# A change to a kernel

A Trainium2 kernel in raw Bass. Each change is traced through the code before it is run; then its result is given, and at the end why.

## The inputs

From the reference program:

~~~python
kernel_name = 'mk_adj_ffn_d1_adj_r2_4bbfe2'
~~~

The reference program's inputs, by name, type and shape:

~~~text
x: float32 [16, 512, 128]
adj: float32 [16, 512, 512]
L0_gnn_gamma: float32 [128]
L0_gnn_beta: float32 [128]
L0_gnn_W_self: float32 [128, 128]
L0_gnn_W_neigh: float32 [128, 128]
L0_ffn_Wg: float32 [128, 8]
L0_ffn_bg: float32 [8]
L0_ffn_bias: float32 [8]
L0_ffn_W1: float32 [8, 128, 256]
L0_ffn_b1: float32 [8, 256]
L0_ffn_W2: float32 [8, 256, 128]
L0_ffn_b2: float32 [8, 128]
~~~

## The kernel

This version passes the check below. Parts that the changes do not touch are left out, as marked.

~~~python
from contextlib import ExitStack
import concourse.bass as bass
from concourse import mybir
F32 = mybir.dt.float32
BF16 = mybir.dt.bfloat16
F16 = mybir.dt.float16
I32 = mybir.dt.int32
ALU = mybir.AluOpType
ACT = mybir.ActivationFunctionType
AX_X = mybir.AxisListType.X
RMAX = bass.bass_isa.ReduceOp.max
P = 128
EPS = 1e-5
def gnn_moe_kernel(nc, x, adj, gamma, beta, w_self, w_neigh, w_gate, b_gate, bias_gate, w1, b1, w2, b2, out):
    B, N, D = x.shape
    E, _, H = w1.shape
    T = N // P
    HC = H // P
    TOKENS = B * N
    PAIRS = [(a, b) for a in range(E) for b in range(a + 1, E)]
    NPAIR = len(PAIRS)
    REGION = TOKENS + P
    DUMMY = NPAIR * REGION
    FULL = TOKENS // P
    TILES = FULL + NPAIR
    LEAD, REST, WA, TOKEN = D, D + D // 2, 2 * D, 2 * D + 2
    ROW = 2 * D + 4
    BOUND = 40.0
    SKIPPED = 1 << 20
    RING, HEAD = 12, 8
    PAYS = 3
    assert N == T * P == 512 and D == P and E == 8 and B % 2 == 0 and HC == 2
    sorted_rows = nc.dram_tensor("sorted_rows", (DUMMY + P, ROW), F32, kind="Internal").ap()
# ... lines 34 to 36 left out
    with ExitStack() as ctx:
        def sb(name, shape, dt=F32):
            return ctx.enter_context(nc.sbuf_tensor(name, shape, dt))
        def pair_of(name, shape, dt=F32):
            return [sb(f"{name}{i}", shape, dt) for i in range(2)]
        def bank(name):
            return ctx.enter_context(nc.psum_tensor(name, [P, 512], F32))
        def sem(name):
            return ctx.enter_context(nc.semaphore(name))
        def sem2(name):
            return [sem(f"{name}{i}") for i in range(2)]
# ... lines 48 to 50 left out
        before = sb("before", [P, P], BF16)
# ... lines 52 to 91 left out
        inv12 = sb("inv12", [P, 1])
# ... lines 93 to 115 left out
        pay = [sb(f"pay{i}", [P, T, ROW]) for i in range(PAYS)]
# ... lines 117 to 119 left out
        norm2 = pair_of("norm2", [P, 2, T])
        x2 = pair_of("x2", [P, T, D])
        x1_t = pair_of("x1_t", [P, T * P])
        lo8 = pair_of("lo8", [P, T, E])
# ... lines 124 to 168 left out
        def parts_of(row):
            return row[..., LEAD:WA].bitcast(F16)
# ... lines 171 to 187 left out
        pre_ready, abs_ready, xo_ready, ln_ready = sem("pre_ready"), sem("abs_ready"), sem("xo_ready"), sem("ln_ready")
        x1_ready, var2_ready, y2_ready, x2_ready = sem("x1_ready"), sem("var2_ready"), sem("y2_ready"), sem("x2_ready")
        x1_t_made, x1_t_ready = sem("x1_t_made"), sem("x1_t_ready")
        logits_made, logits_read, gap_ready, e_ready = (
            sem("logits_made"), sem("logits_read"), sem("gap_ready"), sem("e_ready"))
        pick_ready, rank_made, slot_ready = sem("pick_ready"), sem("rank_made"), sem("slot_ready")
        pay_ready, norm2_ready, token_ready = sem("pay_ready"), sem("norm2_ready"), sem("token_ready")
        counted, gnn_folds_made, gate_fold_made = sem("counted"), sem("gnn_folds_made"), sem("gate_fold_made")
        stat_steps, norm_steps, degree_steps = sem("stat_steps"), sem("norm_steps"), sem("degree_steps")
# ... lines 197 to 203 left out
        t_made, xt_ready = sem("t_made"), sem("xt_ready")
        lead_ready, split_ready, ident_made = sem("lead_ready"), sem("split_ready"), sem("ident_made")
        h_made, hh_ready, hl_ready = sem("h_made"), sem("hh_ready"), sem("hl_ready")
        y_made, ya_ready, yo_ready = sem("y_made"), sem("ya_ready"), sem("yo_ready")
        class Item:
            def __init__(self, n):
                self.n, self.par, self.turn = n, n % 2, n // 2
                self.ring, self.lap = n % PAYS, n // PAYS
        def pipeline(count, stages, step, between=None):
            def at(i):
                return Item(i) if 0 <= i < count else None
            for i in range(count + stages - 1):
                step(*[at(i - j) for j in range(stages)])
                if between:
                    between(i)
        def after(eng, signal, value):
            if not isinstance(value, int) or value > 0:
                eng.wait_ge(signal, value)
        class Steps:
            def __init__(self, eng, own, n, per):
                self.eng, self.own, self.base, self.per, self.n = eng, own, n * per, per, 0
            def then(self, ins):
                self.n += 1
                assert self.n <= self.per
                ins.then_inc(self.own, 1)
                value = self.base + self.n
                yield
                self.eng.wait_ge(self.own, value)
            def close(self):
                assert self.n == self.per, (self.n, self.per)
        def weave(*chains):
            chains = [c for c in chains if c]
            while chains:
                for c in list(chains):
                    if next(c, chains) is chains:
                        chains.remove(c)
        def in_turn(*chains):
            for c in chains:
                if c:
                    yield from c
        def each(ap, n):
            return ap.unsqueeze(2).broadcast_to([P, T, n])
        def per_tile(ap, n):
            return ap.unsqueeze(1).broadcast_to([P, T, n])
        def adj_loads(g):
            return g.turn + g.par
        U = 4
        ACT_PARTS = 3
        POOL_BLANK, POOL_ALL = 5, 23
        DVE_SHIFT, DVE_FOLD, DVE_PEAK, DVE_SCALE, DVE_ALL = 5, 7, 8, 22, 26
        class Tile:
            def __init__(self, i, turn=0):
                self.n, self.par = turn * RING + i, i % 2
                self.slot, self.lap = i % RING, turn + i // RING
                self.out, self.out_lap = i % U, turn * (RING // U) + i // U
        def tile_pipeline(eng, stages, step):
            def at(i):
                return Tile(i) if 0 <= i < TILES else None
            assert (TILES - HEAD) % RING == 0 and HEAD >= U + stages - 1 and HEAD % U == 0 and RING % U == 0
            for i in range(HEAD):
                step(*[at(i - j) for j in range(stages)])
# ... lines 265 to 269 left out
        def expert_numbers(eng, g, lo, hi):
            _, numbers = nc.values_load_multi_w_load_instructions(
                table[0:1, bass.ds(g.n, 1), 1 + lo:1 + hi], engines=[eng.engine], min_val=0, max_val=E - 1,
                skip_runtime_bounds_check_because="the table was made with numbers of experts alone")
            return numbers
        FOLDS = 4
# ... lines 276 to 278 left out
        def _(sp_e):
            def load_graph(g):
                after(sp_e, u_ready, g.n - 1)
                sp_e.dma_start(x_s[g.par][:], x_v[g.n]).then_inc(x_in[g.par], 16)
                after(sp_e, adj_t_made, T * (g.n - 1))
                after(sp_e, deg_ready, g.n - 1)
                if g.n == 0:
                    for t in range(T):
                        sp_e.dma_start(adj_s[0][:, t, :], adj_v[0][:, t, :]).then_inc(adj_first[t], 16)
                else:
                    sp_e.dma_start(adj_s[g.par][:], adj_v[g.n]).then_inc(adj_in[g.par], 16)
            def load_again(g):
                after(sp_e, xo_ready, g.n - 1)
                sp_e.dma_start(xr_s[g.par][:], x_v[g.n]).then_inc(xr_in[g.par], 16)
            def load(g0, g1, g2, g3):
                if g0:
                    load_graph(g0)
                if g3:
                    load_again(g3)
            def load_rest(i):
                if i == 1:
                    sp_e.wait_ge(pool_c, POOL_BLANK)
                    for dst, src in ((b1_row[:], b1.unsqueeze(0)), (b2_in[0:E, :], b2), (b2_in[32:32 + E, :], b2),
                                     (b2_in[64:64 + E, :], b2)):
                        sp_e.dma_start(dst, src).then_inc(biases_in, 16)
                    sp_e.dma_start(w1f[:], w1.rearrange("e d h -> d e h")).then_inc(w1_in, 16)
                if i == 2:
                    sp_e.dma_start(w2f[:], w2.rearrange("e (c h) d -> h e c d", h=P)).then_inc(w2_in, 16)
                    sp_e.dma_start(sorted_rows[DUMMY:DUMMY + P, :], blank_rows[:]).then_inc(pads_out, 16)
            pipeline(B, 4, load, between=load_rest)
            sp_e.wait_ge(tab_ready, 2)
            for ring in range(PAYS):
                sp_e.wait_ge(scattered[ring], 16 * T * len(range(ring, B, PAYS)))
            sp_e.wait_ge(pads_out, 16)
            def load_tiles(n):
                _, first_rows = nc.values_load_multi_w_load_instructions(
                    table[0:1, n:n + U, 0], engines=[sp_e.engine], min_val=0, max_val=DUMMY,
                    skip_runtime_bounds_check_because="the table was made with rows of the sorted tensor alone")
                for k, row in enumerate(first_rows):
                    g, old = Tile(n + k), n + k - RING
                    if old >= 0:
                        sp_e.wait_ge(stored[old % U], 16 * (old // U + 1))
                    sp_e.dma_start(rows_in[:, g.slot, :], sorted_rows[bass.ds(row, P), :]).then_inc(tile_loaded[g.slot], 16)
            def pad(q):
                row = sp_e.value_load(pad_row[0:1, q:q + 1], min_val=0, max_val=DUMMY)
                sp_e.dma_start(sorted_rows[bass.ds(row, P), :], blank_rows[:]).then_inc(pads_out, 16)
# ... lines 325 to 334 left out
        def _(pool):
            count = [0]
            def made(ins, wait=False):
                count[0] += 1
                ins.then_inc(pool_c, 1)
                if wait:
                    pool.wait_ge(pool_c, count[0])
# ... lines 342 to 348 left out
            def constants():
                made(pool.memset(step4[:], PAYS * N))
                for ring in range(PAYS):
                    made(pool.memset(pay[ring][:], 0.0), True)
                    made(pool.iota(pay[ring][:, :, TOKEN].bitcast(I32), [[P, T]], base=(ring - PAYS) * N, channel_multiplier=1,
                                   allow_small_or_imprecise_dtypes=True))
                pool.wait_ge(pool_c, count[0])
# ... lines 356 to 384 left out
            def count_tokens(g):
                after(pool, scattered[g.ring], 16 * T * g.lap)
                pool.tensor_tensor(pay[g.ring][:, :, TOKEN].bitcast(I32), pay[g.ring][:, :, TOKEN].bitcast(I32), step4[:],
                                   ALU.add).then_inc(token_ready, 1)
            def scatter(g):
                pool.wait_ge(token_ready, g.n + 1)
                pool.wait_ge(pay_ready, g.n + 1)
                pool.wait_ge(slot_ready, g.n + 1)
                pool.wait_ge(split_ready, g.n + 1)
                for t in range(T):
                    pool.indirect_dma_start(
                        sorted_rows[:, :], bass.IndirectOffsetOnAxis(ap=slot[g.ring][:, t:t + 1], axis=0),
                        pay[g.ring][:, t, :], None).then_inc(scattered[g.ring], 16)
            def graphs(g0):
                count_tokens(g0)
                scatter(g0)
            constants()
            pool.wait_ge(pool_c, POOL_ALL)
            pool.wait_ge(dve_c, DVE_PEAK)
            pool.partition_all_reduce(peak_all[:], peak2[:], P, RMAX).then_inc(peak_ready, 1)
            pipeline(B, 1, graphs)
            for n in range(TILES):
                pool.wait_ge(yo_ready, n + 1)
# ... lines 408 to 411 left out
        def _(act):
# ... lines 413 to 418 left out
            def root(dst, src, n):
                act.activation(dst[1], src, ACT.Ln).then_inc(n[0], 1)
                act.wait_ge(n[0], n[1])
                return act.activation(dst[0], dst[1], ACT.Exp, scale=-0.5)
            def first_guess(g):
                act.wait_ge(var_ready, g.n + 1)
                r = rs[g.par]
                root((r[:, 1, :], r[:, 2, :]), r[:, 0, :], (ln_var_ready, g.n + 1)).then_inc(y_ready, 1)
            def sum_rows(g):
                if g.n > 0:
                    act.wait_ge(adj_in[g.par], 16 * adj_loads(g))
                after(act, sdeg_ready, g.n - 1)
                for t in range(T):
                    if g.n == 0:
                        act.wait_ge(adj_first[t], 16)
                    last = act.activation(unread[:, t, :], adj_s[g.par][:, t, :], ACT.Copy,
                                          accum_out=deg[g.par][:, 0, t:t + 1])
                last.then_inc(deg_ready, 1)
            def evacuate(g, t):
                act.wait_ge(adj_t_made, T * g.n + t + 1)
                if t == 0:
                    after(act, product_made, g.n - 1)
                act.activation(adj_t[g.par][:, t, :], bank_a[t % 2][:], ACT.Copy,
                               accum_out=deg[g.par][:, 1, t:t + 1]).then_inc(adj_t_ready, 1)
            def degree_guess(g):
                act.wait_ge(degc_ready, g.n + 1)
                d = deg_w[g.par]
                root((d[:, 0], d[:, 1]), deg_c[g.par][:], (ln_deg_ready, g.n + 1)).then_inc(degy_ready, 1)
            def u_out(g):
                act.wait_ge(u_t_made, g.n + 1)
                after(act, v_made, 2 * (g.n - 1))
                act.activation(u_t[g.par][:], bank_x[:], ACT.Identity, bias=1.0).then_inc(u_t_ready, 1)
            def parts_out(g, half):
                act.wait_ge(v_made, 2 * g.n + half + 1)
                act.wait_ge(sdeg_ready, g.n + 1)
                if half == 0:
                    after(act, pre_ready, g.n - 1)
                    after(act, product_made, g.n - 1)
                both = (bank_p, bank_g)[half][:].rearrange("p (t k d) -> p t k d", t=2, k=2)
                act.activation(p_s[g.par][:].rearrange("p (t d) -> p t d", t=T)[:, 2 * half:2 * half + 2, :],
                               both[:, :, 0, :], ACT.Copy)
                for k in range(2):
                    t = 2 * half + k
                    last = act.activation(sv[g.par][:, t, :], both[:, k, 1, :], ACT.Copy,
                                          scale=s_deg[g.par][:, 0, t:t + 1])
                last.then_inc(v_ready, 1)
            def softplus(g):
                act.wait_ge(abs_ready, g.n + 1)
                after(act, x1_ready, g.n - 1)
                act.activation(soft[g.par][:], soft[g.par][:], ACT.Exp, scale=-1.0).then_inc(exp_ready, 1)
                act.wait_ge(exp_ready, g.n + 1)
                act.activation(soft[g.par][:], soft[g.par][:], ACT.Ln, bias=1.0).then_inc(ln_ready, 1)
            def second_guess(g):
                act.wait_ge(var2_ready, g.n + 1)
                r = rs2[g.par]
                root((r[:, 1, :], r[:, 2, :]), r[:, 0, :], (ln_var2_ready, g.n + 1)).then_inc(y2_ready, 1)
            def lead_x(g):
                after(act, scattered[g.ring], 16 * T * g.lap)
                act.wait_ge(x2_ready, g.n + 1)
                act.activation(parts_of(pay[g.ring][:])[:, :, 0:D], x2[g.par][:], ACT.Copy).then_inc(lead_ready, 1)
            def x1_out(g):
                act.wait_ge(x1_t_made, g.n + 1)
                after(act, logits_made, g.n - 1)
                act.activation(x1_t[g.par][:], bank_x[:], ACT.Copy).then_inc(x1_t_ready, 1)
            def gate_exp(g):
                act.wait_ge(gap_ready, g.n + 1)
                after(act, pay_ready, g.n - 1)
                act.activation(e8[g.par][:], gap2[g.par][:], ACT.Exp).then_inc(e_ready, 1)
            def lead_of_weights(part):
                layer, es = part // 2, slice(part % 2 * E // 2, (part % 2 + 1) * E // 2)
                whole = (w1f[:, es, :], w2f[:, es].rearrange("p e c d -> p e (c d)"))[layer]
                act.wait_ge(dve_c, DVE_SCALE)
                act.activation(w_all[:, es, 2 * layer, :], whole, ACT.Copy, scale=scale_f[:, layer:layer + 1]).then_inc(act_c, 1)
            def graphs(g0, g1, g2, g3, g4, g5):
                if g2:
                    evacuate(g2, 2)
                if g3:
                    parts_out(g3, 0)
                    parts_out(g3, 1)
                if g2:
                    evacuate(g2, 3)
                if g4:
                    softplus(g4)
                if g1:
                    sum_rows(g1)
                if g5:
                    gate_exp(g5)
                if g2:
                    u_out(g2)
                if g1:
                    evacuate(g1, 0)
                if g2:
                    degree_guess(g2)
                if g5:
                    lead_x(g5)
                if g1:
                    evacuate(g1, 1)
                if g4:
                    x1_out(g4)
                    second_guess(g4)
                if g0:
                    first_guess(g0)
            def between(i):
                if 8 <= i < 12:
                    lead_of_weights(i - 8)
            pipeline(B, 6, graphs, between=between)
            def turned_x(g):
                act.wait_ge(t_made, g.n + 1)
                act.activation(xt[g.par][:].rearrange("p i t -> p (i t)"), bank_t[g.par][:, 0:P].bitcast(F16),
                               ACT.Copy).then_inc(xt_ready, 1)
            def lead_h(g):
                act.wait_ge(h_made, g.n + 1)
                after(act, y_made, g.n - 1)
                act.activation(hh[g.par][:], bank_h[g.par][:], ACT.Relu).then_inc(hh_ready, 1)
            def place_weights(g):
                after(act, y_made, g.n - (U - 1))
                e, = expert_numbers(act, g, 1, 2)
                act.activation(w_two[g.out][:, 1, 0:ACT_PARTS].rearrange("p i h -> p (i h)"),
                               w_all[:, bass.ds(e, 1), 0:ACT_PARTS, :].rearrange("p e i h -> p (e i h)"),
                               ACT.Copy).then_inc(w_placed_too, 1)
            def tiles(g0, g1, g2, g3):
                if g3:
                    lead_h(g3)
                if g1:
                    turned_x(g1)
                    place_weights(g1)
            act.wait_ge(dve_c, DVE_ALL)
            act.wait_ge(tab_ready, 2)
            tile_pipeline(act, 4, tiles)
        @block.vector
        def _(dve):
            count = [0]
            def made(ins, wait=True):
                count[0] += 1
                ins.then_inc(dve_c, 1)
                if wait:
                    dve.wait_ge(dve_c, count[0])
            def newton(s, r, arg, y, t1, t2, dst):
                yield from s.then(dve.scalar_tensor_tensor(out=t1, in0=y, scalar=-0.5, in1=arg, op0=ALU.mult, op1=ALU.mult))
                yield from s.then(dve.tensor_tensor(t2, t1, y, ALU.mult))
                yield from s.then(dve.scalar_tensor_tensor(out=dst, in0=t2, scalar=1.5, in1=y, op0=ALU.add, op1=ALU.mult))
            def statistics(g):
                dve.wait_ge(x_in[g.par], 16 * (g.turn + 1))
                s = Steps(dve, stat_steps, g.n, 2)
                for t in range(T):
                    last = dve.bn_stats(st[g.par][:, t, :], x_s[g.par][:, t, :])
                    if t < T - 1:
                        yield
                yield from s.then(last)
                for t in range(T):
                    last = dve.bn_aggr(mv[g.par][:, t, :], st[g.par][:, t, :])
                yield from s.then(last)
                s.close()
                dve.tensor_scalar(rs[g.par][:, 0, :], mv[g.par][:, :, 1], 1.0 + EPS, EPS * EPS,
                                  ALU.mult, ALU.add).then_inc(var_ready, 1)
            def normalise(g):
                dve.wait_ge(y_ready, g.n + 1)
                r = rs[g.par]
                s = Steps(dve, norm_steps, g.n, 3)
                yield from newton(s, r, r[:, 0, :], r[:, 1, :], r[:, 2, :], r[:, 3, :], rstd[g.par][:])
                s.close()
                after(dve, u_t_made, g.n - 1)
                for t in range(T):
                    last = dve.tensor_scalar(u_rows[g.par][:, t, :], x_s[g.par][:, t, :], mv[g.par][:, t, 0:1],
                                             rstd[g.par][:, t:t + 1], ALU.subtract, ALU.mult)
                    if t < T - 1:
                        yield
                last.then_inc(u_ready, 1)
            def degrees(g):
                dve.wait_ge(deg_ready, g.n + 1)
                dve.wait_ge(adj_t_ready, T * (g.n + 1))
                dve.tensor_scalar(deg_c[g.par][:], deg[g.par][:], 1e-18, None, ALU.max).then_inc(degc_ready, 1)
            def scale_rows(g):
                dve.wait_ge(degy_ready, g.n + 1)
                after(dve, v_ready, 2 * (g.n - 1))
                d = deg_w[g.par]
                s = Steps(dve, degree_steps, g.n, 5)
                yield from newton(s, None, deg_c[g.par][:], d[:, 0], d[:, 1], d[:, 2], d[:, 3])
                yield from s.then(dve.tensor_scalar(d[:, 1], deg[g.par][:], 0.0, None, ALU.not_equal))
                yield from s.then(dve.tensor_tensor(s_deg[g.par][:], d[:, 3], d[:, 1], ALU.mult))
                s.close()
                dve.tensor_scalar(s_neg[g.par][:], s_deg[g.par][:, 1, :], -1.0, None, ALU.mult).then_inc(sdeg_ready, 1)
            def combine(g):
                dve.wait_ge(v_ready, 2 * (g.n + 1))
                dve.wait_ge(product_made, g.n + 1)
                for t in range(T):
                    c = slice(t * D, (t + 1) * D)
                    last = dve.scalar_tensor_tensor(out=pre[g.par][:, c], in0=bank_z[:, c], scalar=s_neg[g.par][:, t:t + 1],
                                                    in1=p_s[g.par][:, c], op0=ALU.mult, op1=ALU.add)
                last.then_inc(pre_ready, 1)
                after(dve, x1_ready, g.n - 1)
                dve.wait_ge(pre_ready, g.n + 1)
                dve.tensor_scalar(soft[g.par][:].bitcast(I32), pre[g.par][:].bitcast(I32), 0x7FFFFFFF, None,
                                  ALU.bitwise_and).then_inc(abs_ready, 1)
            def outer(g):
                dve.wait_ge(xr_in[g.par], 16 * (g.turn + 1))
                dve.scalar_tensor_tensor(out=xo[g.par][:], in0=pre[g.par][:], scalar=0.0,
                                         in1=xr_s[g.par][:].rearrange("p t d -> p (t d)"),
                                         op0=ALU.max, op1=ALU.add).then_inc(xo_ready, 1)
            def first_sum(g):
                dve.wait_ge(xo_ready, g.n + 1)
                dve.wait_ge(ln_ready, g.n + 1)
                after(dve, scattered[g.ring], 16 * T * g.lap)
                dve.tensor_tensor(pay[g.ring][:, :, 0:D], soft[g.par][:].rearrange("p (t d) -> p t d", t=T),
                                  xo[g.par][:].rearrange("p (t d) -> p t d", t=T), ALU.add).then_inc(x1_ready, 1)
            def second_norm(g):
                dve.wait_ge(x1_ready, g.n + 1)
                s = Steps(dve, stat2_steps, g.n, 2)
                for t in range(T):
                    last = dve.bn_stats(st2[g.par][:, t, :], pay[g.ring][:, t, 0:D])
                    if t < T - 1:
                        yield
                yield from s.then(last)
                for t in range(T):
                    last = dve.bn_aggr(mv2[g.par][:, t, :], st2[g.par][:, t, :])
                yield from s.then(last)
                s.close()
                dve.tensor_scalar(rs2[g.par][:, 0, :], mv2[g.par][:, :, 1], EPS, None, ALU.add).then_inc(var2_ready, 1)
            def second_root(g):
                r = rs2[g.par]
                dve.wait_ge(y2_ready, g.n + 1)
                s = Steps(dve, norm2_steps, g.n, 4)
                yield from newton(s, r, r[:, 0, :], r[:, 1, :], r[:, 2, :], r[:, 3, :], norm2[g.par][:, 1, :])
                yield from s.then(dve.scalar_tensor_tensor(out=r[:, 3, :], in0=mv2[g.par][:, :, 0], scalar=-1.0,
                                                           in1=norm2[g.par][:, 1, :], op0=ALU.mult, op1=ALU.mult))
                s.close()
                dve.tensor_scalar(norm2[g.par][:, 0, :], r[:, 3, :], 1.0, None, ALU.add).then_inc(norm2_ready, 1)
            def second_normalise(g):
                dve.wait_ge(norm2_ready, g.n + 1)
                after(dve, lead_ready, g.n - 1)
                for t in range(T):
                    last = dve.tensor_scalar(x2[g.par][:, t, :], pay[g.ring][:, t, 0:D], norm2[g.par][:, 1, t:t + 1],
                                             norm2[g.par][:, 0, t:t + 1], ALU.mult, ALU.add)
                    if t < T - 1:
                        yield
                last.then_inc(x2_ready, 1)
            def choose(g):
                i = g.par
                lo, eq, ky, l2, m, gap = lo8[i][:], eq8[i][:], ky8[i][:], l28[i][:], m4[i], gap2[i]
                dve.wait_ge(logits_made, g.n + 1)
                dve.wait_ge(norm2_ready, g.n + 1)
                after(dve, pay_ready, g.n - 1)
                after(dve, counted, g.n - 1)
                s = Steps(dve, choose_steps, g.n, 14)
                first = dve.tensor_tensor(lo, logits_p.rearrange("p (t e) -> p t e", t=T), each(norm2[i][:, 1, :], E), ALU.mult)
                first.then_inc(logits_read, 1)
                yield
                dve.wait_ge(logits_read, g.n + 1)
                yield from s.then(dve.tensor_tensor(lo, lo, per_tile(gate_bias[:], E), ALU.add))
                yield from s.then(dve.tensor_reduce(m[:, 0, :], lo, AX_X, ALU.max))
                yield from s.then(dve.tensor_tensor(eq, lo, each(m[:, 0, :], E), ALU.is_equal))
                yield from s.then(dve.tensor_tensor(ky, eq, per_tile(rev[:], E), ALU.mult))
                yield from s.then(dve.tensor_reduce(m[:, 1, :], ky, AX_X, ALU.max))
                yield from s.then(dve.tensor_tensor(eq, per_tile(rev[:], E), each(m[:, 1, :], E), ALU.is_equal))
                yield from s.then(dve.scalar_tensor_tensor(out=l2, in0=eq, scalar=-3.0e38, in1=lo, op0=ALU.mult, op1=ALU.add))
                yield from s.then(dve.tensor_reduce(m[:, 2, :], l2, AX_X, ALU.max))
                dve.tensor_tensor(m[:, 4, :], m[:, 2, :], m[:, 0, :], ALU.subtract)
                yield from s.then(dve.tensor_tensor(eq, l2, each(m[:, 2, :], E), ALU.is_equal))
                yield from s.then(dve.tensor_tensor(ky, eq, per_tile(rev[:], E), ALU.mult))
                yield from s.then(dve.tensor_reduce(m[:, 3, :], ky, AX_X, ALU.max))
                yield from s.then(dve.tensor_tensor(m[:, 5, :], m[:, 1, :], m[:, 3, :], ALU.add))
                yield from s.then(dve.tensor_tensor(w4[i][:, 0, :], m[:, 1, :], m[:, 3, :], ALU.is_gt))
                dve.tensor_tensor(pick[i][:], per_tile(codes[:], NPAIR), each(m[:, 5, :], NPAIR),
                                  ALU.is_equal).then_inc(pick_ready, 1)
                yield from s.then(dve.tensor_tensor(gap[:, 1, :], m[:, 4, :], w4[i][:, 0, :], ALU.mult))
                s.close()
                dve.tensor_tensor(gap[:, 0, :], m[:, 4, :], gap[:, 1, :], ALU.subtract).then_inc(gap_ready, 1)
            def share(g):
                w, e2 = w4[g.par], e8[g.par]
                dve.wait_ge(e_ready, g.n + 1)
                s = Steps(dve, share_steps, g.n, 2)
                yield from s.then(dve.tensor_tensor(w[:, 1, :], e2[:, 0, :], e2[:, 1, :], ALU.add))
                yield from s.then(dve.reciprocal(w[:, 2, :], w[:, 1, :]))
                s.close()
                dve.scalar_tensor_tensor(out=pay[g.ring][:, :, WA:WA + 2].rearrange("p t k -> p k t"), in0=e2[:], scalar=inv12[:],
                                         in1=w[:, 2, :].unsqueeze(1).broadcast_to([P, 2, T]),
                                         op0=ALU.mult, op1=ALU.mult).then_inc(pay_ready, 1)
            def split(g):
                dve.wait_ge(lead_ready, g.n + 1)
                parts = parts_of(pay[g.ring][:])
                dve.tensor_tensor(parts[:, :, D:2 * D], x2[g.par][:], parts[:, :, 0:D],
                                  ALU.subtract).then_inc(split_ready, 1)
            def place(g):
                i = g.par
                dve.wait_ge(rank_made, g.n + 1)
                after(dve, scattered[g.ring], 16 * T * g.lap)
                s = Steps(dve, place_steps, g.n, 2)
                yield from s.then(dve.tensor_tensor(picked[i][:], rank_p, pick[i][:], ALU.mult))
                yield from s.then(dve.tensor_reduce(slot_f[i][:], picked[i][:], AX_X, ALU.add))
                s.close()
                dve.tensor_copy(slot[g.ring][:], slot_f[i][:]).then_inc(slot_ready, 1)
            def rest_of_weights(part):
                layer, es = part // 2, slice(part % 2 * E // 2, (part % 2 + 1) * E // 2)
                whole = (w1f[:, es, :], w2f[:, es].rearrange("p e c d -> p e (c d)"))[layer]
                dve.wait_ge(act_c, part + 1)
                made(dve.scalar_tensor_tensor(out=w_all[:, es, 2 * layer + 1, :], in0=whole, scalar=scale_f[:, layer:layer + 1],
                                              in1=w_all[:, es, 2 * layer, :], op0=ALU.mult, op1=ALU.subtract), False)
            def fold(q):
                dve.wait_ge(folds_made, q + 1)
                part = w1f[:, q * E // FOLDS:(q + 1) * E // FOLDS, :].rearrange("p e h -> p (e h)")
                dve.tensor_tensor(part, part, fold_banks[q][:], ALU.add).then_inc(folds_added, 1)
            def graphs(g0, g1, g2, g3, g4, g5, g6):
                weave(g5 and second_norm(g5), g6 and place(g6), g6 and share(g6))
                if g4:
                    combine(g4)
                if g6:
                    split(g6)
                weave(g5 and second_root(g5), g3 and scale_rows(g3))
                if g4:
                    outer(g4)
                weave(g5 and choose(g5), in_turn(g1 and normalise(g1), g5 and second_normalise(g5), g0 and statistics(g0)))
                if g4:
                    first_sum(g4)
                if g2:
                    degrees(g2)
            def between(i):
                if i == 0:
                    dve.wait_ge(consts_in, 16 * 7)
                    dve.wait_ge(pool_c, POOL_BLANK)
                    dve.tensor_copy(ident_h[:], ident[:]).then_inc(ident_made, 1)
                    made(dve.tensor_tensor(shift_c[:, 0:1], beta_c[:], gamma_c[:], ALU.subtract), False)
                    made(dve.tensor_tensor(w_cat[:, 0:D], w_self_s[:], w_cat[:, D:2 * D], ALU.add), False)
                    made(dve.tensor_tensor(gate_bias[:], gate_in[:, 0, :], gate_in[:, 1, :], ALU.add))
                    made(dve.tensor_scalar(w_fold[:], w_cat[:], gamma_c[:], None, ALU.mult))
                    made(dve.tensor_scalar(shift_c[:, 1:2], shift_c[:, 0:1], 1.0 / D, None, ALU.mult))
                    assert count[0] == DVE_SHIFT
                if i == 1:
                    dve.wait_ge(gnn_folds_made, 1)
                    made(dve.tensor_tensor(w_fold[:], w_fold[:], bank_p[:, 0:2 * D], ALU.add), False)
                    dve.wait_ge(gate_fold_made, 1)
                    made(dve.tensor_tensor(w_gate_c[:], w_gate_s[:], bank_g[:, 0:E], ALU.add))
                    assert count[0] == DVE_FOLD
                if i == 3:
                    dve.wait_ge(w1_in, 16)
                    fold(0)
                    fold(1)
                if i == 4:
                    fold(2)
                    fold(3)
                    dve.wait_ge(w2_in, 16)
                    dve.tensor_reduce(peak2[:, 1:2], w2f[:].rearrange("p e c d -> p (e c d)"), AX_X, ALU.max,
                                      apply_absolute_value=True)
                    dve.wait_ge(folds_added, FOLDS)
                    made(dve.tensor_reduce(peak2[:, 0:1], w1f[:].rearrange("p e h -> p (e h)"), AX_X, ALU.max,
                                           apply_absolute_value=True))
                    assert count[0] == DVE_PEAK
                if i == 5:
                    dve.wait_ge(biases_in, 16 * 4)
                    dve.wait_ge(peak_ready, 1)
                    made(dve.tensor_scalar(peak_c[:], peak_all[:], 1e-9, None, ALU.max))
                    made(dve.tensor_scalar(expo[:], peak_c[:].bitcast(I32), 0x7F800000, None, ALU.bitwise_and))
                    made(dve.tensor_scalar(scale_f[:].bitcast(I32), expo[:], -1.0, float(261 << 23), ALU.mult, ALU.add))
                    made(dve.tensor_scalar(inv_f[:].bitcast(I32), expo[:], float(7 << 23), None, ALU.subtract))
                    made(dve.tensor_tensor(scale12[:], scale_f[:, 0:1], scale_f[:, 1:2], ALU.mult))
                    made(dve.tensor_tensor(inv12[:], inv_f[:, 0:1], inv_f[:, 1:2], ALU.mult))
                    made(dve.tensor_scalar(b2_in[:], b2_in[:], scale12[:], None, ALU.mult))
                    mid, low = slice(32, 64), slice(64, P)
                    made(dve.tensor_copy(b2_all[:], b2_in[:]))
                    made(dve.tensor_tensor(b2_rest[mid, :], b2_in[mid, :], b2_all[mid, :], ALU.subtract), False)
                    made(dve.tensor_tensor(b2_rest[low, :], b2_in[low, :], b2_all[low, :], ALU.subtract))
                    made(dve.tensor_copy(b2_all[mid, :], b2_rest[mid, :]), False)
                    made(dve.tensor_copy(b2_all[low, :], b2_rest[low, :]))
                    made(dve.tensor_tensor(b2_in[low, :], b2_rest[low, :], b2_all[low, :], ALU.subtract))
                    made(dve.tensor_copy(b2_all[low, :], b2_in[low, :]))
                    assert count[0] == DVE_SCALE, count
                if B <= i < B + 4:
                    rest_of_weights(i - B)
            pipeline(B, 7, graphs, between=between)
            assert count[0] == DVE_ALL
            tab = [0]
            def group(*instructions):
                for ins in instructions:
                    ins.then_inc(tab_steps, 1)
                tab[0] += len(instructions)
                dve.wait_ge(tab_steps, tab[0])
# ... lines 794 to 829 left out
            def rest_h(g):
                dve.wait_ge(hh_ready, g.n + 1)
                dve.scalar_tensor_tensor(out=hl[g.par][:], in0=bank_h[g.par][:], scalar=0.0, in1=hh[g.par][:],
                                         op0=ALU.max, op1=ALU.subtract).then_inc(hl_ready, 1)
            def first_expert(g):
                dve.wait_ge(y_made, g.n + 1)
                row = rows_in[:, g.slot, :]
                dve.scalar_tensor_tensor(out=ya[g.par][:], in0=bank_y[g.par][:, 0:D], scalar=row[:, WA:WA + 1],
                                         in1=row[:, 0:D], op0=ALU.mult, op1=ALU.add).then_inc(ya_ready, 1)
            def second_expert(g):
                after(dve, stored[g.out], 16 * g.out_lap)
                dve.wait_ge(ya_ready, g.n + 1)
                row = rows_in[:, g.slot, :]
                dve.scalar_tensor_tensor(out=yo[g.out][:], in0=bank_y[g.par][:, D:2 * D], scalar=row[:, WA + 1:WA + 2],
                                         in1=ya[g.par][:], op0=ALU.mult, op1=ALU.add).then_inc(yo_ready, 1)
            def place_weights(g, second):
                first, = expert_numbers(dve, g, 0, 1)
                after(dve, y_made, g.n - (U - 1))
                dve.tensor_copy(w_two[g.out][:, 0].rearrange("p i h -> p (i h)"),
                                w_all[:, bass.ds(first, 1), :, :].rearrange("p e i h -> p (e i h)"))
                dve.tensor_copy(w_two[g.out][:, 1, ACT_PARTS:4].rearrange("p i h -> p (i h)"),
                                w_all[:, bass.ds(second, 1), ACT_PARTS:4, :].rearrange("p e i h -> p (e i h)")
                                ).then_inc(w_placed, 1)
            def tiles(g0, g1, g2, g3, g4):
                if g4:
                    first_expert(g4)
                if g0:
                    second, = expert_numbers(dve, g0, 1, 2)
                if g2:
                    rest_h(g2)
                if g4:
                    second_expert(g4)
                if g0:
                    place_weights(g0, second)
            dve.wait_ge(tab_ready, 2)
            tile_pipeline(dve, 5, tiles)
        @block.tensor
        def _(pe):
            pe.wait_ge(pool_c, POOL_BLANK)
            def turn_adj(g, t):
                if t == 0 and g.n > 0:
                    pe.wait_ge(adj_in[g.par], 16 * adj_loads(g))
                after(pe, adj_t_ready, T * g.n + t - 1)
                for r in range(T):
                    if t == 0 and g.n == 0:
                        pe.wait_ge(adj_first[r], 16)
                    last = pe.transpose(bank_a[t % 2][:, r * P:(r + 1) * P], adj_s[g.par][:, r, t * P:(t + 1) * P], ident[:])
                last.then_inc(adj_t_made, 1)
            def turn_u(g):
                pe.wait_ge(u_ready, g.n + 1)
                after(pe, x1_t_ready, g.n - 2)
                for t in range(T):
                    last = pe.transpose(bank_x[:, t * P:(t + 1) * P], u_rows[g.par][:, t, :], ident[:])
                last.then_inc(u_t_made, 1)
            def own_and_neighbours(g, half):
                if half == 0:
                    pe.wait_ge(u_t_ready, g.n + 1)
                after(pe, v_ready, 2 * g.n - 1 + half)
                for k in range(2):
                    t = 2 * half + k
                    last_mm = pe.matmul((bank_p, bank_g)[half][:, k * 2 * D:(k + 1) * 2 * D],
                                        u_t[g.par][:, t * P:(t + 1) * P], w_fold[:], start=True, stop=True)
                last_mm.then_inc(v_made, 1)
            def product(g, half):
                pe.wait_ge(v_ready, 2 * g.n + half + 1)
                pe.wait_ge(adj_t_ready, T * g.n + 2 * half + 2)
                if half == 0:
                    after(pe, pre_ready, g.n)
                for t in range(2 * half, 2 * half + 2):
                    for r in range(T):
                        last_mm = pe.matmul(bank_z[:, r * P:(r + 1) * P], adj_t[g.par][:, t, r * P:(r + 1) * P], sv[g.par][:, t, :],
                                            start=(t == 0 and r == 0), stop=(t == T - 1), skip_group_check=True)
                if half == 1:
                    last_mm.then_inc(product_made, 1)
            def turn_x1(g):
                pe.wait_ge(x1_ready, g.n + 1)
                pe.wait_ge(u_t_ready, min(g.n + 3, B))
                for t in range(T):
                    last = pe.transpose(bank_x[:, t * P:(t + 1) * P], pay[g.ring][:, t, 0:D], ident[:])
                last.then_inc(x1_t_made, 1)
            def gate(g):
                pe.wait_ge(x1_t_ready, g.n + 1)
                after(pe, logits_read, g.n)
                if g.n == 0:
                    pe.wait_ge(folds_added, 3)
                for t in range(T):
                    last_mm = pe.matmul(bank_l[:, t * E:(t + 1) * E], x1_t[g.par][:, t * P:(t + 1) * P], w_gate_c[:],
                                   start=True, stop=True)
                last_mm.then_inc(logits_made, 1)
            def pair_cols(lo, hi):
                return bank_r[:, lo * NPAIR:hi * NPAIR]
            def count_before(g):
                if g.n == 0:
                    pe.wait_ge(folds_added, 4)
                    pe.matmul(rank_p, p_row[:], pair_base[:].rearrange("p t q -> p (t q)"), start=True, stop=False,
                              skip_group_check=True)
                pe.wait_ge(pick_ready, g.n + 1)
                for t in range(T):
                    last_mm = pe.matmul(pair_cols(t, t + 1), before[:], pick[g.par][:, t, :], start=False, stop=False,
                                   skip_group_check=True)
                    if t < T - 1:
                        pe.matmul(pair_cols(t + 1, T), ones_bf[:],
                                  pick[g.par][:, t, :].unsqueeze(1).broadcast_to([P, T - 1 - t, NPAIR]),
                                  start=False, stop=False, skip_group_check=True)
                last_mm.then_inc(rank_made, 1)
            def count_rest(g):
                pe.wait_ge(slot_ready, g.n + 1)
                for t in range(T):
                    last_mm = pe.matmul(pair_cols(t, t + 1), upto[:], pick[g.par][:, t, :], start=False, stop=False,
                                   skip_group_check=True)
                    if t > 0:
                        last_mm = pe.matmul(pair_cols(0, t), ones_bf[:],
                                       pick[g.par][:, t, :].unsqueeze(1).broadcast_to([P, t, NPAIR]),
                                       start=False, stop=False, skip_group_check=True)
                last_mm.then_inc(counted, 1)
            def fold(q):
                after(pe, folds_added, q - 1)
                es = slice(q * E // FOLDS, (q + 1) * E // FOLDS)
                pe.matmul(fold_banks[q][:], minus_mean[:], w1f[:, es, :].rearrange("p e h -> p (e h)"),
                          start=True, stop=False)
                pe.matmul(fold_banks[q][:], part_row[:], b1_row[:, es, :].rearrange("p e h -> p (e h)"),
                          start=False, stop=True).then_inc(folds_made, 1)
            def graphs(g0, g1, g2, g3, g4, g5):
                if g5:
                    count_rest(g5)
                if g1:
                    turn_u(g1)
                if g2:
                    product(g2, 0)
                if g0:
                    turn_adj(g0, 0)
                if g2:
                    product(g2, 1)
                if g4:
                    count_before(g4)
                if g0:
                    turn_adj(g0, 1)
                if g3:
                    turn_x1(g3)
                if g1:
                    own_and_neighbours(g1, 0)
                if g0:
                    turn_adj(g0, 2)
                if g1:
                    own_and_neighbours(g1, 1)
                if g3:
                    gate(g3)
                if g0:
                    turn_adj(g0, 3)
            def between(i):
                if i == 0:
                    pe.wait_ge(pool_c, POOL_ALL)
                    pe.wait_ge(dve_c, DVE_SHIFT)
                    pe.matmul(bank_p[:, 0:2 * D], shift_c[:, 1:2].broadcast_to([P, P]), w_cat[:], start=True,
                              stop=True).then_inc(gnn_folds_made, 1)
                    pe.matmul(bank_g[:, 0:E], minus_mean[:], w_gate_s[:], start=True, stop=True).then_inc(gate_fold_made, 1)
                    pe.wait_ge(dve_c, DVE_FOLD)
                if i == 1:
                    pe.wait_ge(biases_in, 16 * 4)
                    pe.wait_ge(w1_in, 16)
                    fold(0)
                    fold(1)
                if i == 2:
                    fold(2)
                    fold(3)
            pipeline(B, 6, graphs, between=between)
            pe.matmul(pair_cols(0, 1), zero_bf[:], pick[0][:, 0, :], start=False, stop=True,
                      skip_group_check=True).then_inc(count_made, 1)
            pe.wait_ge(tab_ready, 1)
            for c in range(3):
                last_mm = pe.matmul(bank_z[:, c * P:(c + 1) * P], tab_cols[:, c:c + 1].broadcast_to([P, P]), ident[:],
                               start=True, stop=True)
            last_mm.then_inc(tab_turned, 1)
            pe.wait_ge(tab_ready, 2)
            def turn_rows(g):
                pe.wait_ge(tile_loaded[g.slot], 16 * (g.lap + 1))
                after(pe, xt_ready, g.n - 1)
                parts, turned = parts_of(rows_in[:, g.slot, :]), bank_t[g.par][:, 0:P].bitcast(F16)
                pe.transpose(turned[:, 0:P], parts[:, 0:D], ident_h[:])
                pe.transpose(turned[:, P:2 * P], parts[:, D:2 * D], ident_h[:]).then_inc(t_made, 1)
            def first_layer(g):
                pe.wait_ge(xt_ready, g.n + 1)
                pe.wait_ge(w_placed, g.n + 1)
                pe.wait_ge(w_placed_too, g.n + 1)
# ... lines 1014 to 1022 left out
            def second_layer(g):
# ... lines 1024 to 1034 left out
                last_mm.then_inc(y_made, 1)
            def tiles(g0, g1, g2, g3, g4):
                if g4:
                    second_layer(g4)
                if g2:
                    first_layer(g2)
                if g0:
                    turn_rows(g0)
            pe.wait_ge(dve_c, DVE_ALL)
            pe.wait_ge(sel_ready, 1)
            pe.wait_ge(ident_made, 1)
            tile_pipeline(pe, 5, tiles)
_INS = ["x", "adj", "L0_gnn_gamma", "L0_gnn_beta", "L0_gnn_W_self", "L0_gnn_W_neigh", "L0_ffn_Wg", "L0_ffn_bg",
        "L0_ffn_bias", "L0_ffn_W1", "L0_ffn_b1", "L0_ffn_W2", "L0_ffn_b2"]
def kernel(**inputs):
# ... lines 1050 to 1055 left out
    for name in _INS:
        a = _np.ascontiguousarray(inputs[name])
        arrays[f"in_{name}_dram"] = a
        args.append(nc.dram_tensor(f"in_{name}_dram", a.shape, _mybir.dt.from_np(a.dtype), kind="ExternalInput").ap())
    shape = inputs["x"].shape
    args.append(nc.dram_tensor("out_dram", shape, _mybir.dt.float32, kind="ExternalOutput").ap())
# ... lines 1062 to 1065 left out
~~~

## The check

Each version is built for the chip and then run in the instruction-level simulator with its race detector on. The run must end, and the outputs must be finite and agree with the reference within bounds. A version can fail by a data race, a semaphore race, a deadlock, NaN or inf, wrong values, a read of memory that it has not written, or a refusal by the build. The simulator fills memory that was never written with NaN and refuses most reads of bytes that still belong to an earlier tile. The race detector takes semaphore waits and drains, with what follows from them, as order. Queue order serves between TensorE's matmuls and transposes, except in the row-tile case below; on another engine it does not order a compute instruction's write after an earlier compute instruction's read, whatever the distance. It also counts as data races, when nothing orders them, two engines on one PSUM bank and 32-partition quadrant, reads included; two matmuls from different row tiles of one tiling mode into one bank and quadrant; and two Pool instructions in which different Q7 cores both read or both write the same 16 partitions, the cores being counted from each operand's start partition. A wait on an engine's compute instruction covers its earlier compute instructions. Most reads of SBUF or PSUM bytes last written under another tensor's name are refused, padding included.

## Change 1, to the kernel above

~~~diff
--- before.py
+++ after.py
@@ -472,6 +472,13 @@
                 act.wait_ge(var2_ready, g.n + 1)
                 r = rs2[g.par]
                 root((r[:, 1, :], r[:, 2, :]), r[:, 0, :], (ln_var2_ready, g.n + 1)).then_inc(y2_ready, 1)
+            def second_normalise(g):
+                act.wait_ge(norm2_ready, g.n + 1)
+                after(act, split_ready, g.n - 1)
+                for t in range(T):
+                    last = act.activation(x2[g.par][:, t, :], pay[g.ring][:, t, 0:D], ACT.Identity,
+                                          bias=norm2[g.par][:, 0, t:t + 1], scale=norm2[g.par][:, 1, t:t + 1])
+                last.then_inc(x2_ready, 1)
             def lead_x(g):
                 after(act, scattered[g.ring], 16 * T * g.lap)
                 act.wait_ge(x2_ready, g.n + 1)
@@ -490,34 +497,35 @@
                 act.wait_ge(dve_c, DVE_SCALE)
                 act.activation(w_all[:, es, 2 * layer, :], whole, ACT.Copy, scale=scale_f[:, layer:layer + 1]).then_inc(act_c, 1)
             def graphs(g0, g1, g2, g3, g4, g5):
+                if g5:
+                    lead_x(g5)
                 if g2:
                     evacuate(g2, 2)
-                if g3:
-                    parts_out(g3, 0)
-                    parts_out(g3, 1)
-                if g2:
                     evacuate(g2, 3)
-                if g4:
-                    softplus(g4)
                 if g1:
                     sum_rows(g1)
-                if g5:
-                    gate_exp(g5)
                 if g2:
-                    u_out(g2)
+                    degree_guess(g2)
+                if g4:
+                    x1_out(g4)
+                if g0:
+                    first_guess(g0)
+                if g4:
+                    second_guess(g4)
                 if g1:
                     evacuate(g1, 0)
+                    evacuate(g1, 1)
+                if g3:
+                    softplus(g3)
                 if g2:
-                    degree_guess(g2)
-                if g5:
-                    lead_x(g5)
+                    parts_out(g2, 0)
                 if g1:
-                    evacuate(g1, 1)
+                    u_out(g1)
+                if g2:
+                    parts_out(g2, 1)
                 if g4:
-                    x1_out(g4)
-                    second_guess(g4)
-                if g0:
-                    first_guess(g0)
+                    second_normalise(g4)
+                    gate_exp(g4)
             def between(i):
                 if 8 <= i < 12:
                     lead_of_weights(i - 8)
@@ -637,21 +645,13 @@
             def second_root(g):
                 r = rs2[g.par]
                 dve.wait_ge(y2_ready, g.n + 1)
+                after(dve, x2_ready, g.n - 1)
                 s = Steps(dve, norm2_steps, g.n, 4)
                 yield from newton(s, r, r[:, 0, :], r[:, 1, :], r[:, 2, :], r[:, 3, :], norm2[g.par][:, 1, :])
                 yield from s.then(dve.scalar_tensor_tensor(out=r[:, 3, :], in0=mv2[g.par][:, :, 0], scalar=-1.0,
                                                            in1=norm2[g.par][:, 1, :], op0=ALU.mult, op1=ALU.mult))
                 s.close()
                 dve.tensor_scalar(norm2[g.par][:, 0, :], r[:, 3, :], 1.0, None, ALU.add).then_inc(norm2_ready, 1)
-            def second_normalise(g):
-                dve.wait_ge(norm2_ready, g.n + 1)
-                after(dve, lead_ready, g.n - 1)
-                for t in range(T):
-                    last = dve.tensor_scalar(x2[g.par][:, t, :], pay[g.ring][:, t, 0:D], norm2[g.par][:, 1, t:t + 1],
-                                             norm2[g.par][:, 0, t:t + 1], ALU.mult, ALU.add)
-                    if t < T - 1:
-                        yield
-                last.then_inc(x2_ready, 1)
             def choose(g):
                 i = g.par
                 lo, eq, ky, l2, m, gap = lo8[i][:], eq8[i][:], ky8[i][:], l28[i][:], m4[i], gap2[i]
@@ -718,17 +718,16 @@
                 part = w1f[:, q * E // FOLDS:(q + 1) * E // FOLDS, :].rearrange("p e h -> p (e h)")
                 dve.tensor_tensor(part, part, fold_banks[q][:], ALU.add).then_inc(folds_added, 1)
             def graphs(g0, g1, g2, g3, g4, g5, g6):
-                weave(g5 and second_norm(g5), g6 and place(g6), g6 and share(g6))
                 if g4:
                     combine(g4)
+                    outer(g4)
                 if g6:
                     split(g6)
                 weave(g5 and second_root(g5), g3 and scale_rows(g3))
-                if g4:
-                    outer(g4)
-                weave(g5 and choose(g5), in_turn(g1 and normalise(g1), g5 and second_normalise(g5), g0 and statistics(g0)))
+                weave(g5 and choose(g5), in_turn(g1 and normalise(g1), g0 and statistics(g0)))
                 if g4:
                     first_sum(g4)
+                weave(g4 and second_norm(g4), g5 and place(g5), g5 and share(g5))
                 if g2:
                     degrees(g2)
             def between(i):
@@ -949,32 +948,30 @@
                           start=True, stop=False)
                 pe.matmul(fold_banks[q][:], part_row[:], b1_row[:, es, :].rearrange("p e h -> p (e h)"),
                           start=False, stop=True).then_inc(folds_made, 1)
-            def graphs(g0, g1, g2, g3, g4, g5):
-                if g5:
-                    count_rest(g5)
-                if g1:
-                    turn_u(g1)
+            def graphs(g0, g1, g2, g3, g4):
                 if g2:
                     product(g2, 0)
+                if g4:
+                    count_before(g4)
+                if g3:
+                    turn_x1(g3)
+                if g2:
+                    product(g2, 1)
                 if g0:
                     turn_adj(g0, 0)
-                if g2:
-                    product(g2, 1)
-                if g4:
-                    count_before(g4)
-                if g0:
                     turn_adj(g0, 1)
-                if g3:
-                    turn_x1(g3)
                 if g1:
                     own_and_neighbours(g1, 0)
-                if g0:
-                    turn_adj(g0, 2)
-                if g1:
-                    own_and_neighbours(g1, 1)
                 if g3:
                     gate(g3)
                 if g0:
+                    turn_u(g0)
+                if g4:
+                    count_rest(g4)
+                if g1:
+                    own_and_neighbours(g1, 1)
+                if g0:
+                    turn_adj(g0, 2)
                     turn_adj(g0, 3)
             def between(i):
                 if i == 0:
@@ -992,7 +989,7 @@
                 if i == 2:
                     fold(2)
                     fold(3)
-            pipeline(B, 6, graphs, between=between)
+            pipeline(B, 5, graphs, between=between)
             pe.matmul(pair_cols(0, 1), zero_bf[:], pick[0][:, 0, :], start=False, stop=True,
                       skip_group_check=True).then_inc(count_made, 1)
             pe.wait_ge(tab_ready, 1)
~~~

### Trace

1. The diff, in order.
 - ACT gains `second_normalise`, which reads `pay` and `norm2`, writes `x2`, waits `norm2_ready` and `split_ready`, and increments `x2_ready`.
 - ACT `graphs` is reordered. `softplus` moves g4→g3, `parts_out` g3→g2, `u_out` g2→g1, `gate_exp` g5→g4. `lead_x` goes first.
 - DVE `second_root` gains `after(dve, x2_ready, g.n - 1)`.
 - DVE loses `second_normalise` and its `lead_ready` wait.
 - DVE `graphs`: `outer` follows `combine`; `second_norm` (g4), `place` and `share` (g5) move behind `first_sum`.
 - PE `graphs`: `turn_u` g1→g0, `count_rest` g5→g4, five stages instead of six.

2. New ACT instruction. `bias=norm2[...,0,t]` and `scale=norm2[...,1,t]` are [P,1] fp32 SBUF operands. The Trainium skill's "ScalarE: Activation LUTs" page gives `func(scale*in+bias)` with per-partition pointers for both. The result is x·rstd + (1 − mean·rstd), the same formula as the removed `ALU.mult, ALU.add`, with one rounding fewer. Logits come from x1, not x2, so routing is unaffected.

3. Is its input ready? `norm2_ready >= n+1` is incremented by the last instruction of `second_root(n)`. DVE has by then waited on `x1_ready` and on its own steps, so x1 in `pay` and both halves of `norm2` are covered.

4. Can x2 be overwritten early? Parity repeats at n−2. The readers are `lead_x(n-2)` on ACT and `split(n-2)` on DVE. `split` waits `lead_ready`, and `after(act, split_ready, g.n - 1)` demands splits 0..n−2, so both reads precede the write. Graph 0 and 1 need no wait. `lead_x(n)` waits `x2_ready` n+1 for the read-after-write on ACT.

5. Can norm2 be overwritten under ACT? `second_root(n)` writes parity n%2 and waits `x2_ready >= n-1`, hence ACT's reads for n−2 have finished. DVE's own `choose(n-2)` read was waited through `logits_read`. The hazard is shut.

6. Pay slot reuse. `first_sum(n+3)` overwrites columns 0:D after `scattered`; that scatter waits `split_ready`, which follows `lead_x`, which follows `x2_ready`. The new ACT read is therefore inside the chain. `share` writes `pay` after `first_sum` of the same graph, which waited `scattered`.

7. bank_x, shared by `turn_u` and `turn_x1`. Iteration 0: `turn_u(0)`. Iteration 1: `own_and_neighbours(0,0)` waits `u_t_ready` 1, then `turn_u(1)`. Iteration 2: wait 2, then `turn_u(2)`. Iteration 3: `turn_x1(0)` waits `u_t_ready` 3, `gate(0)` waits `x1_t_ready` 1, and `turn_u(3)` asks for `x1_t_ready` 1. Iteration 10: `turn_x1(7)` waits 10 (u_out 0..9), `turn_u(10)` waits 8 (x1_out 0..7). At the end `min(g.n + 3, B)` caps at B, and successive `turn_x1` are separated by `gate`'s wait. Every write follows the ACT read.

8. Other banks. bank_p: `own(n,0)` waits v_ready 2n−1, exactly `parts_out(n-1,0)`; bank_g waits 2n. bank_z: `product(n,0)` waits pre_ready n. bank_l: `gate(n)` waits logits_read n. bank_r: `count_rest(n)` waits slot_ready n+1, so `place` has read; `count_before(n+1)` comes next iteration on PE, and each accumulation group keeps its order. bank_a is governed by adj_t_ready as before. `fold_banks` is in the omitted lines; `gate(0)` and `count_before(0)` keep their folds_added waits of 3 and 4.

9. Deadlock, steady round k; A, D, P are iterations of ACT, DVE, PE.
 - A k early: `evacuate(k-2,3)` needs P k−2; `degree_guess(k-2)` needs `degrees` at the end of D k.
 - D k needs gate_exp(k−5) and softplus(k−4) of A k−1, `evacuate(k-2,3)` earlier in A k, and rank_made from `count_before(k-5)` early in P k−1, whose own wait is for `choose(k-5)`, earlier in D k.
 - A k: `x1_out(k-4)` needs `turn_x1(k-4)` in P k−1, which needs first_sum(k−4) of D k and u_out(k−2) of A k−1.
 - A k late: `softplus(k-3)` needs combine(k−3) at the start of D k+1; `parts_out(k-2,0)` needs scale_rows(k−2) in D k+1, which needs degree_guess(k−2), earlier in A k; `second_root(k-4)` woven with it needs second_guess(k−4), also earlier.
 - `second_normalise(k-4)` needs that second_root; `gate_exp(k-4)` needs choose(k−4), D k+1, whose logits come from P k−1.
 - `split(k-5)` in D k+1 needs lead_x(k−5) at the head of A k.
 - `u_out(k-1)` needs turn_u(k−1) in P k−1, behind gate(k−4), which needs x1_out(k−4), already issued.
No arrow points back.

10. Loads. `statistics(k+1)` needs the x load of `load_graph(k+1)`: u_ready k; the adj load behind it also needs adj_t_made T·k (end of P k−1) and deg_ready k (`sum_rows(k-1)`, before A k's late part). P k−1's last transposes need evac(k−1,0/1), also before that part.

11. Prologue. P0 now includes `turn_u(0)`, needing normalise(0) in D1, ahead of DVE's `between(1)`, which waits for PE's `between(0)`. A1 frees bank_a for `turn_adj(0,2)`. DVE `between(3)` needs folds_made 1 and 2 from PE `between(1)`; D3 asks nothing of P3. PE `between(2)` then gets folds_added 1 and 2, and `between(4)` finishes the folds before gate(0).

12. Weight splitting: does ACT's new lookahead block it? ACT `between(8+p)` now follows A 8+p, which needs D 9+p. DVE `between(B+p)` waits act_c p+1. B = 8 would make a cycle. `TILES = 4B+28` with `(TILES - HEAD) % RING == 0` gives 4B+20 divisible by 12, so B ≡ 1 mod 3; B is even, and ACT must reach i = 11 within B+5 trips. The least B is 10, where D 9+p precedes `between(10+p)`. The cycle cannot arise.

13. Moved DVE parts. `outer` reads `pre` after combine's `pre_ready` wait. `second_norm(n)`, `place` and `share` use separate step semaphores; mv2 and rs2 of n are read by second_root(n) next iteration. `slot_f` reuse is ordered by `counted`, waited in choose(n). Last trips: ACT i=B+4 does lead_x(B−1), DVE i=B+5 does split(B−1), PE i=B+3 does count_rest(B−1).

14. Weighing. No fault was found. The riskiest new access is ACT's read of `norm2`, closed by `after(dve, x2_ready, g.n - 1)`; the overwrite of `x2` is closed by `after(act, split_ready, g.n - 1)`. The closest scheduling hazard is step 12, excluded by the tile-count assertion. The forecast is a pass, with residual doubt over the reordering and the unseen bank aliases.

Verdict before the run: it passes the check (chance of passing: 88 in 100).

### Result

The version read memory that it had not written, or went out of bounds.

~~~text
RuntimeError: Attempt to read data for sbuf tensor inv12 (id: 50) accessed memory that's uninitialized
~~~

## Trying a fix

The message says that the SBUF tensor `inv12` was read while uninitialised. Its only printed write is in the vector engine's `between`, under `if i == 5:`, as `inv_f[:, 0:1]` times `inv_f[:, 1:2]`. Its printed reader is the last instruction of `share`. `pipeline` calls `step` before `between`, so this write follows all of round 5. Before the change `share(g6)` first ran in round 6. The new line `weave(g4 and second_norm(g4), g5 and place(g5), g5 and share(g5))` runs `share` of graph 0 in round 5, ahead of the write. A repair has to form the scales by the end of round 4. Running that block at `i == 4`, after the `DVE_PEAK` block, does so and keeps the earlier `share`. Among the printed consumers of setup values, no other one comes ahead of its producer.

~~~diff
--- before.py
+++ after.py
@@ -762,5 +762,5 @@
                                            apply_absolute_value=True))
                     assert count[0] == DVE_PEAK
-                if i == 5:
+                if i == 4:
                     dve.wait_ge(biases_in, 16 * 4)
                     dve.wait_ge(peak_ready, 1)
~~~

The scales are then made and waited for before round 5, so `share` of graph 0 finds `inv12` written. The counts stay 8, then 22. `peak_ready` needs only Pool's constants and the `DVE_PEAK` count just made, and the biases are requested after the loader's round 1, so the earlier waits close no visible cycle. The remaining risk is a second fault of the reordering, hidden until now, or a left-out line; it is modest beside the direct cure. Chance of passing: 85 in 100.

The patched version passed the check.

The run confirms the cure, and that no second fault lay behind it in the simulator; the patched version was not run on a chip. The patch keeps all of change 1. The vector engine now waits for `peak_ready` one trip earlier. That `peak_ready` needs no more than Pool's constants and the `DVE_PEAK` count rests partly on left-out lines. The try said that a repair has to form the scales by the end of round 4, which is too strict. By the code, keeping `share` at `g6` would also put this read behind the write, at the cost of that part of the change; it was not run.

## Why change 1 failed

The rule, from the code and the message, is that memory must be written before its first read; here it is a scalar operand. In the kernel before the change the distance in trips put the read behind the write: `share` took `g6`, so graph 0 reached it one trip after the write, for which `made` had waited. A chip would be harmed too: by the code, graph 0's weights at `WA` would be scaled by whatever those bytes held, then scattered.

The trace in hindsight. Step 13 fell short at "`second_norm(n)`, `place` and `share` use separate step semaphores". The sentence holds, but the step checked only semaphores and per-graph buffers, and took the constant operand as already made. Step 11 walked the prologue through `between(1)`, `between(3)` and `between(4)` and stopped one short of `between(5)`, the place that mattered. Its clause that `between(4)` finishes the folds before gate(0) also says too much: `gate(0)` waits for three of the four folds, and `count_before(0)` waits for all four. That slip did not cause the failure.

Step 12 compared trips in this very way for the weight splitting, but not for the scale constants. Step 14's "No fault was found" therefore falls. The result does not contradict the deadlock reasoning of steps 9 and 12: the patched version keeps the new order of the graph stages and passes.

To carry over. When a stage moves to an earlier trip of a software pipeline, list the one-time constants it reads and compare its new first trip with the trip whose `between(i)` writes them, remembering that `between(i)` runs after that trip's stages.
